# Moving the TensorE-made part of the edge gathers to another group of each turn, spreading its one-hot work over seven groups and giving it one tail group

A Trainium2 kernel in raw Bass, reviewed for correctness before it was run.

## The reference

~~~python
import numpy as np
import jax
import jax.numpy as jnp
def _softmax(x, axis=-1):
    return jax.nn.softmax(x, axis=axis)
def _gelu(x):
    return jax.nn.gelu(x, approximate=True)
def _silu(x):
    return jax.nn.silu(x)
def _sigmoid(x):
    return jax.nn.sigmoid(x)
def _layernorm(x, axis=-1, eps=1e-05):
    m = jnp.mean(x, axis=axis, keepdims=True)
    v = jnp.var(x, axis=axis, keepdims=True)
    return (x - m) / jnp.sqrt(v + eps)
def _scatter_add(tgt, idx, src, axis=0):
    return tgt.at[idx].add(src)
def _segment_sum(src, seg, n):
    return jax.ops.segment_sum(src, seg, n)
kernel_name = 'mk_gnn_resnorm_d1_gnn_r8_0db782'
def setup_inputs(seed: int=0):
    np.random.seed(seed)
    _w = jnp.asarray
    def _rec_inputs():
        import jax
        import jax.numpy as jnp
        _gk = jax.random.key(seed)
        x = -0.0001006 + 1 * jax.random.normal(jax.random.fold_in(_gk, 1), (6250, 96), jnp.float32)
        src = jax.random.randint(jax.random.fold_in(_gk, 2), (100000,), 0, 6250, jnp.int32)
        dst = jax.random.randint(jax.random.fold_in(_gk, 3), (100000,), 0, 6250, jnp.int32)
        _o = jnp.argsort(dst, stable=True)
        src = src[_o]
        dst = dst[_o]
        edge_attr_96 = 5.93493e-05 + 1.00006 * jax.random.normal(jax.random.fold_in(_gk, 11), (100000, 96), jnp.float32)
        return (x, src, dst, edge_attr_96)
    x, src, dst, edge_attr_96 = _rec_inputs()
    def _L0_gnn_setup():
        import jax, jax.numpy as jnp
        import numpy as np
        N_NODES = 6250
        N_EDGES = 100000
        IN_DIM = 96
        NUM_HEADS = 8
        HEAD_DIM = IN_DIM // NUM_HEADS
        key = jax.random.key(seed)
        ks = jax.random.split(key, 11)
        s = 1.0 / np.sqrt(IN_DIM)
        return {'x': jax.random.normal(ks[0], (N_NODES, IN_DIM), dtype=jnp.float32), 'edge_index': jax.random.randint(ks[1], (2, N_EDGES), 0, N_NODES, dtype=jnp.int64), 'edge_attr': jax.random.normal(ks[2], (N_EDGES, IN_DIM), dtype=jnp.float32), 'Wq': jax.random.normal(ks[3], (IN_DIM, IN_DIM), dtype=jnp.float32) * s, 'bq': jax.random.normal(ks[4], (IN_DIM,), dtype=jnp.float32) * s, 'Wk': jax.random.normal(ks[5], (IN_DIM, IN_DIM), dtype=jnp.float32) * s, 'bk': jax.random.normal(ks[6], (IN_DIM,), dtype=jnp.float32) * s, 'We': jax.random.normal(ks[7], (IN_DIM, IN_DIM), dtype=jnp.float32) * s, 'be': jax.random.normal(ks[8], (IN_DIM,), dtype=jnp.float32) * s, 'Wv': jax.random.normal(ks[9], (IN_DIM, IN_DIM), dtype=jnp.float32) * s, 'bv': jax.random.normal(ks[10], (IN_DIM,), dtype=jnp.float32) * s}
    _L0_gnn_all = _L0_gnn_setup()
    _L0_gnn_in = {k: v for k, v in _L0_gnn_all.items() if k in ('Wq', 'bq', 'Wk', 'bk', 'We', 'be', 'Wv', 'bv')}
    del _L0_gnn_all
    return {'x': x, 'src': src, 'dst': dst, 'edge_attr_96': edge_attr_96, 'L0_gnn_Wq': _L0_gnn_in['Wq'], 'L0_gnn_bq': _L0_gnn_in['bq'], 'L0_gnn_Wk': _L0_gnn_in['Wk'], 'L0_gnn_bk': _L0_gnn_in['bk'], 'L0_gnn_We': _L0_gnn_in['We'], 'L0_gnn_be': _L0_gnn_in['be'], 'L0_gnn_Wv': _L0_gnn_in['Wv'], 'L0_gnn_bv': _L0_gnn_in['bv']}
def reference(x, src, dst, edge_attr_96, L0_gnn_Wq, L0_gnn_bq, L0_gnn_Wk, L0_gnn_bk, L0_gnn_We, L0_gnn_be, L0_gnn_Wv, L0_gnn_bv):
    import jax
    import jax.numpy as jnp
    def _L0_gnn_ref(x, edge_index, edge_attr, Wq, bq, Wk, bk, We, be, Wv, bv):
        import jax, jax.numpy as jnp
        import numpy as np
        N_NODES = 6250
        N_EDGES = 100000
        IN_DIM = 96
        NUM_HEADS = 8
        HEAD_DIM = IN_DIM // NUM_HEADS
        N = x.shape[0]
        H, D = (NUM_HEADS, HEAD_DIM)
        Q_h = (x @ Wq + bq).reshape(N, H, D)
        K_h = (x @ Wk + bk).reshape(N, H, D)
        V_h = (x @ Wv + bv).reshape(N, H, D)
        E = (edge_attr @ We + be).reshape(-1, H, D)
        src_idx = edge_index[0]
        dst_idx = edge_index[1]
        src = K_h[src_idx]
        dest = Q_h[dst_idx]
        score = src * dest / jnp.sqrt(jnp.asarray(D, x.dtype))
        score = score * E
        score = jnp.exp(jnp.clip(score.sum(-1, keepdims=True), -5.0, 5.0))
        msg = V_h[src_idx] * score
        wV = jax.ops.segment_sum(msg, dst_idx, num_segments=N)
        Z = jax.ops.segment_sum(score, dst_idx, num_segments=N)
        h_out = wV / (Z + 1e-06)
        return h_out.reshape(N, H * D)
    edge_index = jnp.stack([src, dst])
    x = _layernorm(x + _L0_gnn_ref(x, edge_index, edge_attr_96, L0_gnn_Wq, L0_gnn_bq, L0_gnn_Wk, L0_gnn_bk, L0_gnn_We, L0_gnn_be, L0_gnn_Wv, L0_gnn_bv), axis=-1)
    return x
_drawn_inputs = setup_inputs
def setup_inputs(seed=0):
    import zlib
    import numpy as np
    out = dict(_drawn_inputs(seed))
    spreads = {}
    factors = {}
    for name, (base, spread) in spreads.items():
        noise = np.random.default_rng([zlib.crc32(name.encode()), seed]).standard_normal(out[name].shape)
        drawn = base * np.exp(spread * noise) if base else spread * noise
        out[name] = jnp.asarray(drawn.astype(out[name].dtype))
    for name, factor in factors.items():
        out[name] = (out[name] * factor).astype(out[name].dtype)
    return out
~~~

## The kernel before

This version passed the check below.

Parts that the change does not touch are left out, as marked.

~~~python
import concourse.bass as bass
from concourse import mybir
from contextlib import ExitStack
P = 128
N = 6250
E = 100000
D = 96
H = 8
HD = D // H
DA = D + 1
T = 8
GE = T * P
NB = 96
TAIL_TILES = (8, 4, 2)
NG = NB + len(TAIL_TILES)
NW = -(-N // P)
NR = (NW + 1) * P
ML = D + H
EPS_Z = 1e-6
EPS_LN = 1e-5
U = 8
TURNS = NB // U
XG = 4
KV_CHUNKS = (4, 6, 10, 10, 8, 6, 4, 2)
Q_CHUNKS = (10, 10, 10, 10, 5, 5)
OT = NW
QB = 5
QW = 42
QR = 3 * QW
RB = 5
NX = NR + RB * P - P
ZT = 9
T1 = T + 1
BATCH_STEPS = 14
CUT = 5
PK, PT0 = 7, 4
PE_EDGES = (T - PT0) * P
OH, OH_FIRST = 16, 12
XP_CHUNKS = 5
OH_SHARE = (9, 8, 8, 8, 8, 8)
BATCH_PLACES = {(0, 2): (0,), (0, 4): (1,), (1, 0): (2,), (1, 4): (3,), (2, 0): (4,), (2, 2): (5,), (2, 4): (6,),
                (3, 2): (7,), (3, 4): (8,), (4, 2): (9,), (4, 3): (10,), (4, 4): (11,), (4, 5): (12,), (5, 4): (13,)}
LAST_SUMS = (9, 20)
def chunked(sizes):
    return [(sum(sizes[:c]), size) for c, size in enumerate(sizes)]
def lap(r, k, ring):
    return (U // ring) * r + k // ring + 1
def gnn_program(nc, xT, ones, xrows, src, src_group, dst_group, dst_tile, eaT, w_node, w_edge, out):
    f32, bf16, i32 = mybir.dt.float32, mybir.dt.bfloat16, mybir.dt.int32
    ALU, ACT, AX = mybir.AluOpType, mybir.ActivationFunctionType, mybir.AxisListType
    kv_table = nc.dram_tensor("kv_table", (NR, 2 * D), f32, kind="Internal").ap()
    q_table = nc.dram_tensor("q_table", (NR, 3 * D), bf16, kind="Internal").ap()
    rel_table = nc.dram_tensor("rel_table", (NG, GE), bf16, kind="Internal").ap()
    range_table = nc.dram_tensor("range_table", (NG, 5), f32, kind="Internal").ap()
    acc_table = nc.dram_tensor("acc_table", (NX, ML), f32, kind="Internal").ap()
    ctx = ExitStack()
    with ctx:
        def sb(name, shape, dt):
            return ctx.enter_context(nc.sbuf_tensor(name, shape, dt))
        def ps(name, shape, dt):
            return ctx.enter_context(nc.psum_tensor(name, shape, dt))
        sems = []
        def sem(name):
            sems.append(ctx.enter_context(nc.semaphore(name)))
            return sems[-1]
        wn = sb("wn", [DA, 3 * D], f32)
        we = sb("we", [DA, D], f32)
        xt = sb("xt", [P, NR], f32)
        kv = sb("kv", [P, U, T, 2 * D], f32)
        kv_stage = kv[:].rearrange("p s t f -> p (s t) f")[:, 0:NR // P]
        q_parts = sb("q_parts", [P, NR // P, 3, D], bf16)
        q_rest = sb("q_rest", [P, 2, QB, D], f32)
# ... lines 73 to 168 left out
        x_in, x_hi, x_rest, x_mid, x_parts = sem("x_in"), sem("x_hi"), sem("x_rest"), sem("x_mid"), sem("x_parts")
        src_in, src_cast, oh_made, oh_used = sem("src_in"), sem("src_cast"), sem("oh_made"), sem("oh_used")
        picked_up, pconv_mm, pconv_up = sem("picked_up"), sem("pconv_mm"), sem("pconv_up")
        gathers_begun, stores_begun = sem("gathers_begun"), sem("stores_begun")
        def tiles(at):
            return TAIL_TILES[at - NB] if at >= NB else T
        def onehot_of(t):
            return onehot[:, t % OH] if t % OH < OH_FIRST else onehot_more[:, t % OH - OH_FIRST]
        def onehots(k):
            return range(sum(OH_SHARE[:k]), sum(OH_SHARE[:k + 1])) if k < len(OH_SHARE) else range(0)
        def engine_turns(eng, body):
            for k in range(U):
                body(0, k, k)
            with eng.Fori(1, TURNS - 1) as r:
                for k in range(U):
                    body(r, k, U + k)
            for at in range(NB - U, NG + 1):
                body(at // U, at % U, at)
        def edge_pass(first):
            def pooled(at):
                return PT0 if first and U <= at < NB and at % U == PK else tiles(at)
            def load_rel(eng, r, k):
                eng.dma_start(rel[:, k % 4], rel_table[bass.ds(U * r + k, 1), :].broadcast_to([P, GE])
                              ).then_inc(rel_in[k % 4], 16)
            def load_idx(eng, g):
                eng.dma_start(idx[:, g % U], src[g]).then_inc(idx_in[g % U], 16)
            def load_ea(eng, r, k):
                eng.dma_start(ea[0:D, k % 2], eaT[bass.ds(U * r + k, 1)].rearrange("o d e -> (o d) e")
                              ).then_inc(ea_in[k % 2], 16)
            def load_windows(eng, r, k):
                _, bases = nc.values_load_multi_w_load_instructions(
                    qbase_int[0:1, bass.ds(2 * U * r + 2 * k, 2)], engines=[eng.engine], min_val=0, max_val=NR - QW)
                for h in range(2):
                    eng.dma_start(qwin[0:QR, k % 2, h],
                                  q_table[bass.ds(bases[h], QW), :].rearrange("p (s d) -> (p s) d", s=3)
                                  ).then_inc(qwin_in[k % 2], 16)
            with nc.Block() as block:
                @block.sync
                def _(sp):
                    if first:
                        sp.dma_start(wn[:], w_node).then_inc(w_in, 16)
                        for c, (tile, size) in enumerate(chunked(KV_CHUNKS)):
                            cols = slice(tile * P, (tile + size) * P)
                            sp.dma_start(xt[0:D, cols], xT[:, cols]).then_inc(xt_in[c], 16)
                            if c == 0:
                                sp.dma_start(xt[D:DA, :], ones).then_inc(ones_in, 16)
                            if c == 1:
                                sp.dma_start(dstg[:], dst_group).then_inc(dst_in, 16)
                                sp.dma_start(dstp[:], dst_tile).then_inc(dst_in, 16)
                        sp.dma_start(we[:], w_edge).then_inc(we_in, 16)
                        for s in range(2):
                            sp.dma_start(ea[D:DA, s], ones[:, 0:GE]).then_inc(we_in, 16)
                        for c, (tile, size) in enumerate(chunked(KV_CHUNKS)):
                            sp.wait_ge(kv_up, (tile + size) // 2)
# ... lines 223 to 227 left out
                            if c == 2:
                                sp.wait_ge(range_out, 16)
                                sp.dma_start(ranges_all[:].rearrange("p g c -> p (g c)"),
                                             range_table.rearrange("g c -> (g c)").unsqueeze(0)
                                             .broadcast_to([P, NG * 5])).then_inc(range_in, 16)
                    sp.wait_ge(tables_up, 1)
                    sp.dma_start(rel_table, rel_group[:]).then_inc(rel_out, 16)
# ... lines 235 to 240 left out
                    if first:
                        for c, (tile, size) in enumerate(chunked(Q_CHUNKS)):
# ... lines 243 to 245 left out
                            sp.dma_start(q_table[tile * P:(tile + size) * P, :].rearrange("(p t) f -> p t f", p=P),
                                         q_parts[:, tile:tile + size].rearrange("p t s d -> p t (s d)")
                                         ).then_inc(q_out, 16)
                        sp.wait_ge(q_out, 16 * len(Q_CHUNKS))
                    else:
                        first_loads()
                    for g in range(2):
                        load_windows(sp, 0, g)
                    if first:
                        sp.wait_ge(zero_set, 1)
                        sp.dma_start(acc_table.rearrange("(p u t) f -> p u (t f)", p=P, t=ZT),
                                     zeros[:].unsqueeze(1).broadcast_to([P, NX // P // ZT, ZT * ML])
                                     ).then_inc(acc_zeroed, 16)
                        sp.wait_ge(acc_zeroed, 16)
                    def base_of(g):
                        return sp.value_load(base_int[0:1, bass.ds(g, 1)], min_val=0, max_val=NR - P)
                    def batch_out(r):
                        base = sp.value_load(cut_int[0:1, bass.ds(r - 1, 1)], min_val=0, max_val=NR - P)
                        sp.wait_ge(fin_done, r)
                        sp.dma_start(out[bass.ds(base, RB * P), :].rearrange("(p t) d -> p (t d)", p=P),
                                     ob[:].rearrange("p t d -> p (t d)")).then_inc(ob_out, 16)
                    def windows(r, k, at):
                        if at >= NB:
                            return
                        g = U * r + k
                        if first and at == 0:
                            sp.wait_ge(conv_mm, T // 2 * XG)
                            sp.dma_start(x_nodes.rearrange("p t d -> p (t d)"),
                                         xrows[0:NW * P, :].rearrange("(p t) d -> p (t d)", p=P)).then_inc(x_in, 16)
                        if first and k == 3 and at + U < NB:
                            if at >= U:
                                sp.wait_ge(src_cast, r)
                                sp.sem_inc(stores_begun, 1)
                            sp.dma_start(src_wide[:], src_group[bass.ds(U * r + U + PK, 1), PT0 * P:GE]
                                         .broadcast_to([P, PE_EDGES])).then_inc(src_in, 16)
                        base = base_of(g)
                        if at >= 1:
                            sp.wait_ge(acc_out, 16 * g)
                            sp.sem_inc(stores_begun, 1)
                        if first and k == CUT + 1:
                            sp.wait_ge(hb_in, 16 * (r + 1))
                            sp.sem_inc(stores_begun, 1)
                        sp.wait_ge(evac_done, g + 1)
                        sp.dma_start(acc_table[bass.ds(base, P), :], accs[:, k % 4]).then_inc(acc_out, 16)
                        if first and k == CUT + 1 and at >= U:
                            batch_out(r)
                            sp.wait_ge(ob_out, 16 * r)
                            sp.sem_inc(ob_free, 1)
                        if first and k == CUT:
                            base = sp.value_load(cut_int[0:1, bass.ds(r, 1)], min_val=0, max_val=NR - P)
                            if at >= U:
                                sp.wait_ge(batch_steps, BATCH_STEPS * r - BATCH_STEPS + 4)
                                sp.sem_inc(stores_begun, 1)
                            sp.dma_start(xb[:].rearrange("p t d -> p (t d)"),
                                         xrows[bass.ds(base, RB * P), :].rearrange("(p t) d -> p (t d)", p=P)
                                         ).then_inc(xb_in, 16)
                            sp.wait_ge(acc_out, 16 * (g + 1))
# ... lines 303 to 309 left out
                    if first:
                        for n in range(3):
                            sp.dma_start(xlast[:, n], xrows[bass.ds(bases[n], P), :]).then_inc(xlast_in, 16)
                        batch_out(TURNS)
                        sp.wait_ge(ob_out, 16 * TURNS)
                        for n in range(2):
                            sp.wait_ge(last_fin, n + 1)
                            if n == 1:
                                sp.wait_ge(last_out, 16)
                            sp.dma_start(out[bass.ds(bases[n], P), :], outw[:, n]).then_inc(last_out, 16)
                        sp.wait_ge(last_out, 32)
                    sp.wait_ge(acc_out, 16 * NB)
                    if first:
                        sp.wait_ge(last_fin, 3)
                        sp.dma_start(out[bass.ds(bases[2], P), :], outw[:, 2]).then_inc(last_out, 16)
                    sp.wait_ge(evac_done, NB + 1)
                    sp.dma_start(acc_table[bass.ds(bases[2], P), :], accs[:, NB % 4]).then_inc(acc_out, 16)
                    sp.wait_ge(acc_out, 16 * (NB + 1))
                    if first:
                        sp.wait_ge(last_out, 48)
                @block.gpsimd
                def _(pool):
                    if first:
                        nc.gpsimd.iota(node_id[:], pattern=[[0, 1]], base=0, channel_multiplier=1,
                                       allow_small_or_imprecise_dtypes=True).then_inc(ids_made, 1)
                        nc.gpsimd.iota(node_row[:], pattern=[[1, P]], base=0, channel_multiplier=0,
                                       allow_small_or_imprecise_dtypes=True).then_inc(ids_made, 1)
                        nc.gpsimd.iota(node_of[:], pattern=[[1, NW]], base=0, channel_multiplier=NW,
                                       allow_small_or_imprecise_dtypes=True).then_inc(ids_made, 1)
                    def gathers(r, k, at):
                        if at >= NG:
                            return
                        g = U * r + k
                        if at >= U:
                            pool.wait_ge(msg_done, g - U + 1)
                        if first and at == XG:
                            pool.wait_ge(kv_out, 16 * len(KV_CHUNKS))
                        pool.wait_ge(idx_in[k], 16 * (r + 1))
                        pool.sem_inc(gathers_begun, 1)
                        for t in range(pooled(at)):
                            sources = bass.IndirectOffsetOnAxis(ap=idx[:, k, t:t + 1], axis=0)
                            if first and at < XG:
                                pool.indirect_dma_start(xg[:, k, t], None, xrows, sources).then_inc(xg_in[k], 16)
                            else:
                                pool.indirect_dma_start(kv[:, k, t], None, kv_table, sources
                                                        ).then_inc(kv_in[k], 16)
                    engine_turns(pool, gathers)
                    for s in range(U):
                        groups = len(range(s, NG, U)) - (1 if first and s < XG else 0)
                        missing = (T - TAIL_TILES[s]) if s < len(TAIL_TILES) else 0
                        if first and s == PK:
                            missing = (T - PT0) * (TURNS - 1)
                        pool.wait_ge(kv_in[s], 16 * (T * groups - missing))
                    if first:
                        for s in range(XG):
                            pool.wait_ge(xg_in[s], 16 * T)
                    nc.gpsimd.dma_reset()
                @block.tensor
                def _(pe):
# ... lines 369 to 397 left out
                    def to_edges_q(r, k, at):
# ... lines 399 to 401 left out
                        if at >= 1:
                            pe.wait_ge(qk_done, g)
                        for t in range(tiles(at)):
                            last = nc.tensor.matmul(
                                psQ[:, t % 2, t // 2 * D:(t // 2 + 1) * D],
# ... lines 407 to 409 left out
                    def to_edges_e(r, k, at):
                        g = U * r + k
                        pe.wait_ge(ea_in[k % 2], 16 * lap(r, k, 2))
                        if at >= 1:
                            pe.wait_ge(qke_done, g)
                        for t in range(tiles(at)):
                            last = nc.tensor.matmul(
                                psE[:, t % 2, t // 2 * D:(t // 2 + 1) * D],
                                ea[:, k % 2, t * P:(t + 1) * P], we[:], start=True, stop=True)
                        last.then_inc(e_done, 1)
                    def pick_nodes(r, k):
                        if k == 0:
                            pe.wait_ge(pconv_up, 2 * r - 1)
                        for t in onehots(k):
                            pe.wait_ge(oh_made, NW * r - NW + t + 1)
                            for s in range(3):
                                last = nc.tensor.matmul(ps_pick[0:D, 0:PE_EDGES], q_parts[:, t, s], onehot_of(t),
                                                        start=(t == 0 and s == 0), stop=(t == NW - 1 and s == 2))
                            last.then_inc(oh_used, 1)
                    def convert_picked(r, half):
                        if half == 0:
                            pe.wait_ge(picked_up, r)
                        else:
                            pe.wait_ge(pconv_up, 2 * r)
                        for j in range(2):
                            last = nc.tensor.matmul(ps_pick[:, j * 2 * D:(j + 1) * 2 * D],
                                                    x_edges[:, (2 * half + j) * P:(2 * half + j + 1) * P],
                                                    wn[:, 0:2 * D], start=True, stop=True)
                        last.then_inc(pconv_mm, 1)
                    def products(r, k, at):
                        g = U * r + k
                        picks = first and U <= at < NB
                        if at + 1 < NG:
                            if picks and k == PK - 1:
                                convert_picked(r, 0)
                            to_edges_q(r, k + 1, at + 1)
                            to_edges_e(r, k + 1, at + 1)
                            if picks and k == PK - 1:
                                convert_picked(r, 1)
                        if at < NG:
                            s = k % 2
                            pe.wait_ge(place_done, g + 1)
                            pe.wait_ge(wt_done, g + 1)
                            if 1 <= at <= NB:
                                pe.wait_ge(evac_done, g)
                            pe.wait_ge(msg_done, g + 1)
                            for t in range(tiles(at)):
                                opens, closes = t == 0 and at <= NB, t == tiles(at) - 1
                                closes = closes and (at == 0 or at == NG - 1)
                                last = nc.tensor.matmul(psA[:, 0:ML], place[:, s, t], msg[:, s, t],
                                                        start=opens, stop=closes)
                            if 1 <= at <= NB:
                                last = nc.tensor.matmul(psA[:, 0:ML], place[:, s, T], accs[:, (k - 1) % 4],
                                                        start=False, stop=(at < NB))
                            last.then_inc(sum_done, 1)
                        if picks and k < len(OH_SHARE):
                            pick_nodes(r, k)
                        if first and at == U - 1:
                            pe.wait_ge(x_parts, XP_CHUNKS)
                            pe.sem_inc(oh_used, 1)
                    if first:
                        pe.wait_ge(ids_up, 2)
                        for n in range(2 * XG):
# ... lines 473 to 479 left out
                        def convert(g):
                            turned_x = xt[0:DA, g * GE:(g + 1) * GE]
                            for b in range(T // 2):
                                n = T // 2 * g + b
# ... lines 484 to 502 left out
                def _(act):
# ... lines 504 to 532 left out
                    if first:
# ... lines 534 to 537 left out
                        for g in range(XG):
                            load_idx(act, U + g)
                        act.wait_ge(kv_out, 16 * len(KV_CHUNKS))
                        for n in range(T // 2 * XG):
                            act.wait_ge(conv_mm, n + 1)
                            nc.scalar.activation(
                                kv[:, 2 * n // T, 2 * n % T:2 * n % T + 2],
                                conv_banks[n % 2][:, 0:4 * D].rearrange("p (j f) -> p j f", j=2), ACT.Copy
                            ).then_inc(conv_up, 1)
                        act.wait_ge(conv_up, T // 2 * XG)
                    def x_chunk(tensor, c):
                        each = -(-NW // XP_CHUNKS)
                        return tensor[:, c * each:min(c * each + each, NW)]
                    def leading_x(c):
                        if c == 0:
                            act.wait_ge(q_out, 16 * len(Q_CHUNKS))
                            act.wait_ge(x_in, 16)
                        nc.scalar.activation(x_chunk(q_parts, c)[:, :, 0], x_chunk(x_nodes, c), ACT.Copy
                                             ).then_inc(x_hi, 1)
                    def middle_x(c):
                        act.wait_ge(x_rest, c + 1)
                        nc.scalar.activation(x_chunk(q_parts, c)[:, :, 1], x_chunk(x_nodes, c), ACT.Copy
                                             ).then_inc(x_mid, 1)
                    def keep_picked(r, half):
                        act.wait_ge(pconv_mm, 2 * r - 1 + half)
                        nc.scalar.activation(
                            kv[:, PK, PT0 + 2 * half:PT0 + 2 * half + 2],
                            ps_pick[:, 0:4 * D].rearrange("p (j f) -> p j f", j=2), ACT.Copy).then_inc(pconv_up, 1)
                    def batch_square(r):
                        act.wait_ge(batch_steps, BATCH_STEPS * r - BATCH_STEPS + 7)
                        nc.scalar.activation(y2[:], yb[:], ACT.Square).then_inc(squared, 1)
                    def batch_rstd(r):
                        act.wait_ge(batch_steps, BATCH_STEPS * r - BATCH_STEPS + 9)
# ... lines 571 to 580 left out
                    def weights(r, k, at):
                        g = U * r + k
                        if first and 2 <= at < 2 + XP_CHUNKS:
                            leading_x(at - 2)
                        if first and 3 <= at < 3 + XP_CHUNKS:
                            middle_x(at - 3)
                        if first and U <= at < NB and k == PK - 1:
                            act.wait_ge(oh_used, NW * r + 1)
                            nc.scalar.activation(x_edges[0:D], ps_pick[0:D, 0:PE_EDGES], ACT.Copy).then_inc(picked_up, 1)
                        if first and at == NB:
                            batch_square(r)
                            batch_rstd(r)
                        if first and at == NB + 1:
                            last_rstd(0, 2)
                        if 1 <= at <= NB:
                            if at >= 5:
                                act.wait_ge(acc_out, 16 * (g - 4))
                            act.wait_ge(sum_done, g)
                            nc.scalar.activation(accs[:, (k - 1) % 4], psA[:, 0:ML], ACT.Copy
                                                 ).then_inc(evac_done, 1)
                        if first and U <= at < NB:
                            if k == 3:
                                batch_square(r)
                            if k == 4:
                                batch_rstd(r)
                        if at < NG:
                            act.wait_ge(clip_done, g + 1)
                            if at >= 1:
                                act.wait_ge(msg_done, g)
                            nt = tiles(at)
                            nc.scalar.activation(ps_wt[:, 0:nt * H], clipped[:, k % 2, 0:nt * H], ACT.Exp
                                                 ).then_inc(exp_done, 1)
                            if at >= 2:
                                act.wait_ge(sum_done, g - 1)
                            nc.scalar.activation(msg[:, k % 2, 0:nt, D:ML],
                                                 clipped[:, k % 2, 0:nt * H].rearrange("p (t h) -> p t h", t=nt),
                                                 ACT.Exp).then_inc(wt_done, 1)
                            if first and U <= at < NB and k == PK - 1:
                                keep_picked(r, 0)
                                keep_picked(r, 1)
                        if at + 3 < NG:
                            load_rel(act, r, k + 3)
                        if at + 2 < NG:
                            load_ea(act, r, k + 2)
                            load_windows(act, r, k + 2)
                        if at + U < NG and not (first and at < XG):
                            act.dma_start(idx[:, k], src[bass.ds(g + U, 1)].rearrange("o p t -> (o p) t")
                                          ).then_inc(idx_in[k], 16)
                    act.sem_inc(pconv_up, 1)
                    engine_turns(act, weights)
                    if first:
# ... lines 632 to 636 left out
                def _(dve):
# ... lines 638 to 642 left out
                    if first:
                        dve.wait_ge(ids_made, 3)
                        nc.vector.tensor_copy(ps_ids, node_row[:]).then_inc(ids_up, 1)
                        nc.vector.tensor_scalar(identity[:], node_row[:], node_id[:], None, ALU.is_equal
                                                ).then_inc(ids_up, 1)
                        nc.vector.memset(zeros[:], 0.0).then_inc(zero_set, 1)
                        dve.wait_ge(dst_in, 32)
                        halves = dstg[:].rearrange("g (h e) -> g h e", h=2)
# ... lines 651 to 748 left out
                    def make_place(r, k, at):
                        g = U * r + k
                        np_ = T1 if at <= NB else tiles(at)
                        if at >= 2:
                            dve.wait_ge(sum_done, g - 1)
                        nc.vector.tensor_tensor(
                            place[:, k % 2, 0:np_], ps_ids.unsqueeze(1).broadcast_to([P, np_, P]),
                            rel_tile[:, bass.ds(g * T1, np_)].unsqueeze(2).broadcast_to([P, np_, P]),
                            ALU.is_equal).then_inc(place_done, 1)
                    def x_chunk(tensor, c):
                        each = -(-NW // XP_CHUNKS)
                        return tensor[:, c * each:min(c * each + each, NW)]
                    def rest_x(c):
                        dve.wait_ge(x_hi, c + 1)
                        nc.vector.tensor_tensor(x_chunk(x_nodes, c), x_chunk(x_nodes, c), x_chunk(q_parts, c)[:, :, 0],
                                                ALU.subtract).then_inc(x_rest, 1)
                    def last_x(c):
                        dve.wait_ge(x_mid, c + 1)
                        nc.vector.tensor_tensor(x_chunk(q_parts, c)[:, :, 2], x_chunk(x_nodes, c),
                                                x_chunk(q_parts, c)[:, :, 1], ALU.subtract).then_inc(x_parts, 1)
                    def make_onehots(r, k):
                        if k == 0:
                            dve.wait_ge(oh_used, NW * r - NW + 1)
                            dve.wait_ge(src_in, 16 * r)
                            nc.vector.tensor_copy(src_short[:], src_wide[:]).then_inc(src_cast, 1)
                            dve.wait_ge(src_cast, r)
                        for t in onehots(k):
                            if t >= OH:
                                dve.wait_ge(oh_used, NW * r - NW + t - OH + 2)
                            nc.vector.tensor_scalar(onehot_of(t), src_short[:], node_of[:, t:t + 1], None,
                                                    ALU.is_equal).then_inc(oh_made, 1)
                    def batch_step(n, r):
                        if n == 0:
                            dve.wait_ge(hb_in, 16 * r)
                        else:
                            dve.wait_ge(batch_steps, BATCH_STEPS * r - BATCH_STEPS + n)
                        yh = yb[:].rearrange("p t (h d) -> p t h d", h=H)
# ... lines 786 to 861 left out
                    def arithmetic(r, k, at):
                        if at == NG:
                            return
                        g = U * r + k
                        s = k % 2
                        nt = tiles(at)
                        def between(place):
                            if not first or not U <= at < NB:
                                return
                            for n in BATCH_PLACES.get((k, place), ()):
                                batch_step(n, r)
                        if first and at == NB:
                            for n in range(7, BATCH_STEPS):
                                batch_step(n, r)
                        if first and U <= at < NB and k < len(OH_SHARE):
                            make_onehots(r, k)
                        dve.wait_ge(q_done, g + 1)
                        if at >= 1:
                            dve.wait_ge(qke_done, g)
                        if first and at < XG:
                            dve.wait_ge(conv_up, T // 2 * (k + 1))
                        else:
                            fills = r if first and k < XG else r + 1
                            if first and k == PK and at >= U:
                                dve.wait_ge(kv_in[k], 16 * (PT0 * r + T))
                                dve.wait_ge(pconv_up, 2 * r + 1)
                            else:
                                dve.wait_ge(kv_in[k], 16 * (T * fills - (T - nt)))
                        by_bank = dict(b=2, t=nt // 2)
                        nc.vector.tensor_tensor(
                            qk[:, 0:nt].rearrange("p (t b) d -> p b t d", **by_bank),
                            psQ[:, :, 0:nt // 2 * D].rearrange("p b (t d) -> p b t d", d=D),
                            kv[:, k, 0:nt, 0:D].rearrange("p (t b) d -> p b t d", **by_bank),
                            ALU.mult).then_inc(qk_done, 1)
                        dve.wait_ge(e_done, g + 1)
# ... lines 897 to 923 left out
                        nc.vector.tensor_tensor(
                            msg[:, s, 0:nt, 0:D].rearrange("p t (h d) -> p t h d", h=H),
                            kv[:, k, 0:nt, D:2 * D].rearrange("p t (h d) -> p t h d", h=H),
                            ps_wt[:, 0:nt * H].rearrange("p (t h) -> p t h", t=nt).unsqueeze(3)
                            .broadcast_to([P, nt, H, HD]), ALU.mult).then_inc(msg_done, 1)
                        between(4)
                        if at + 2 < NG:
# ... lines 931 to 954 left out
        def all_outputs():
# ... lines 956 to 963 left out
            with nc.Block() as block:
                @block.sync
                def _(sp):
                    sp.dma_start(hsum, acc_table[0:NW * P, :].rearrange("(p t) f -> p t f", p=P)).then_inc(w_in, 16)
                    sp.dma_start(xr, xrows[0:NW * P, :].rearrange("(p t) f -> p t f", p=P)).then_inc(we_in, 16)
                    sp.wait_ge(fin_done, 1)
                    sp.dma_start(out[0:NW * P, :].rearrange("(p t) f -> p t f", p=P), y).then_inc(kv_out, 16)
                    sp.wait_ge(kv_out, 16)
                @block.scalar
# ... lines 973 to 1013 left out
def kernel(x, src, dst, edge_attr_96, L0_gnn_Wq, L0_gnn_bq, L0_gnn_Wk, L0_gnn_bk, L0_gnn_We, L0_gnn_be,
           L0_gnn_Wv, L0_gnn_bv):
    import numpy as np
    import concourse.bacc as bacc
    from concourse.bass_utils import run_bass_kernel_spmd
    x, src, dst, ea = (np.asarray(a) for a in (x, src, dst, edge_attr_96))
    wq, bq, wk, bk, we, be, wv, bv = (np.asarray(a) for a in (
        L0_gnn_Wq, L0_gnn_bq, L0_gnn_Wk, L0_gnn_bk, L0_gnn_We, L0_gnn_be, L0_gnn_Wv, L0_gnn_bv))
    xT = np.zeros((D, NR), x.dtype)
    xT[:, :N] = x.T
    xrows = np.zeros((NX, D), x.dtype)
    xrows[:N] = x
    src_pad = np.zeros((NG, GE), src.dtype)
    dst_pad = np.full((NG, GE), N, dst.dtype)
    ea_pad = np.zeros((NG, GE, D), ea.dtype)
    first_edge = 0
    for g in range(NG):
        held = min((TAIL_TILES[g - NB] if g >= NB else T) * P, E - first_edge)
        src_pad[g, :held] = src[first_edge:first_edge + held]
        dst_pad[g, :held] = dst[first_edge:first_edge + held]
        ea_pad[g, :held] = ea[first_edge:first_edge + held]
        first_edge += held
    arrays = {
        "xT": xT,
        "ones": np.ones((1, NR), x.dtype),
        "xrows": xrows,
        "src": np.ascontiguousarray(src_pad.reshape(NG, T, P).transpose(0, 2, 1)),
        "src_group": src_pad,
        "dst_group": dst_pad,
        "dst_tile": np.ascontiguousarray(dst_pad.reshape(NG * T, P).T),
        "eaT": np.ascontiguousarray(ea_pad.transpose(0, 2, 1)),
        "w_node": np.concatenate([np.concatenate([wk, wv, wq], 1), np.concatenate([bk, bv, bq])[None]], 0),
        "w_edge": np.concatenate([we, be[None]], 0),
    }
    nc = bacc.Bacc("TRN2", target_bir_lowering=False, num_devices=1)
    args = [nc.dram_tensor(n, a.shape, mybir.dt.from_np(a.dtype), kind="ExternalInput").ap()
            for n, a in arrays.items()]
    out = nc.dram_tensor("out", (NX, D), mybir.dt.float32, kind="ExternalOutput").ap()
    gnn_program(nc, *args, out)
    r = run_bass_kernel_spmd(nc, [arrays], core_ids=[0])
    return r.results[0]["out"][:N]
~~~

## The change

In each turn of eight groups, one group takes part of its K/V rows from one-hot matmuls instead of Pool gathers. The change moves that group from slot 7 to slot 1 of the following turn. The one-hots and picks are spread evenly, seven at each of k = 1 to 7, and the conversion runs at k = 0 of the next turn. The four tiles of tail group 97 are also made this way. The first two turns are unrolled, and a compact `src_picked` table supplies the source ids.

~~~diff
--- before.py
+++ after.py
@@ -32,21 +32,21 @@
 ZT = 9
 T1 = T + 1
 BATCH_STEPS = 14
 CUT = 5
-PK, PT0 = 7, 4
+PK, PT0 = 1, 4
 PE_EDGES = (T - PT0) * P
-OH, OH_FIRST = 16, 12
+OH, OH_FIRST = 14, 12
 XP_CHUNKS = 5
-OH_SHARE = (9, 8, 8, 8, 8, 8)
+OH_SHARE = 7
 BATCH_PLACES = {(0, 2): (0,), (0, 4): (1,), (1, 0): (2,), (1, 4): (3,), (2, 0): (4,), (2, 2): (5,), (2, 4): (6,),
                 (3, 2): (7,), (3, 4): (8,), (4, 2): (9,), (4, 3): (10,), (4, 4): (11,), (4, 5): (12,), (5, 4): (13,)}
 LAST_SUMS = (9, 20)
 def chunked(sizes):
     return [(sum(sizes[:c]), size) for c, size in enumerate(sizes)]
 def lap(r, k, ring):
     return (U // ring) * r + k // ring + 1
-def gnn_program(nc, xT, ones, xrows, src, src_group, dst_group, dst_tile, eaT, w_node, w_edge, out):
+def gnn_program(nc, xT, ones, xrows, src, src_picked, dst_group, dst_tile, eaT, w_node, w_edge, out):
     f32, bf16, i32 = mybir.dt.float32, mybir.dt.bfloat16, mybir.dt.int32
     ALU, ACT, AX = mybir.AluOpType, mybir.ActivationFunctionType, mybir.AxisListType
     kv_table = nc.dram_tensor("kv_table", (NR, 2 * D), f32, kind="Internal").ap()
     q_table = nc.dram_tensor("q_table", (NR, 3 * D), bf16, kind="Internal").ap()
@@ -174,20 +174,22 @@
             return TAIL_TILES[at - NB] if at >= NB else T
         def onehot_of(t):
             return onehot[:, t % OH] if t % OH < OH_FIRST else onehot_more[:, t % OH - OH_FIRST]
         def onehots(k):
-            return range(sum(OH_SHARE[:k]), sum(OH_SHARE[:k + 1])) if k < len(OH_SHARE) else range(0)
+            return range(OH_SHARE * (k - 1), OH_SHARE * k)
         def engine_turns(eng, body):
-            for k in range(U):
-                body(0, k, k)
-            with eng.Fori(1, TURNS - 1) as r:
+            for at in range(2 * U):
+                body(at // U, at % U, at)
+            with eng.Fori(2, TURNS - 1) as r:
                 for k in range(U):
-                    body(r, k, U + k)
+                    body(r, k, 2 * U + k)
             for at in range(NB - U, NG + 1):
                 body(at // U, at % U, at)
         def edge_pass(first):
             def pooled(at):
-                return PT0 if first and U <= at < NB and at % U == PK else tiles(at)
+                if not first or at < 2 * U or at % U != PK:
+                    return tiles(at)
+                return PT0 if at < NB else 0
             def load_rel(eng, r, k):
                 eng.dma_start(rel[:, k % 4], rel_table[bass.ds(U * r + k, 1), :].broadcast_to([P, GE])
                               ).then_inc(rel_in[k % 4], 16)
             def load_idx(eng, g):
@@ -275,10 +277,10 @@
                         if first and k == 3 and at + U < NB:
                             if at >= U:
                                 sp.wait_ge(src_cast, r)
                                 sp.sem_inc(stores_begun, 1)
-                            sp.dma_start(src_wide[:], src_group[bass.ds(U * r + U + PK, 1), PT0 * P:GE]
-                                         .broadcast_to([P, PE_EDGES])).then_inc(src_in, 16)
+                            sp.dma_start(src_wide[:], src_picked[bass.ds(r + 1, 1), :].broadcast_to([P, PE_EDGES])
+                                         ).then_inc(src_in, 16)
                         base = base_of(g)
                         if at >= 1:
                             sp.wait_ge(acc_out, 16 * g)
                             sp.sem_inc(stores_begun, 1)
@@ -336,9 +338,9 @@
                                        allow_small_or_imprecise_dtypes=True).then_inc(ids_made, 1)
                         nc.gpsimd.iota(node_of[:], pattern=[[1, NW]], base=0, channel_multiplier=NW,
                                        allow_small_or_imprecise_dtypes=True).then_inc(ids_made, 1)
                     def gathers(r, k, at):
-                        if at >= NG:
+                        if at >= NG or pooled(at) == 0:
                             return
                         g = U * r + k
                         if at >= U:
                             pool.wait_ge(msg_done, g - U + 1)
@@ -357,9 +359,9 @@
                     for s in range(U):
                         groups = len(range(s, NG, U)) - (1 if first and s < XG else 0)
                         missing = (T - TAIL_TILES[s]) if s < len(TAIL_TILES) else 0
                         if first and s == PK:
-                            missing = (T - PT0) * (TURNS - 1)
+                            missing = T * groups - T - PT0 * (TURNS - 2)
                         pool.wait_ge(kv_in[s], 16 * (T * groups - missing))
                     if first:
                         for s in range(XG):
                             pool.wait_ge(xg_in[s], 16 * T)
@@ -417,9 +419,9 @@
                                 psE[:, t % 2, t // 2 * D:(t // 2 + 1) * D],
                                 ea[:, k % 2, t * P:(t + 1) * P], we[:], start=True, stop=True)
                         last.then_inc(e_done, 1)
                     def pick_nodes(r, k):
-                        if k == 0:
+                        if k == 1:
                             pe.wait_ge(pconv_up, 2 * r - 1)
                         for t in onehots(k):
                             pe.wait_ge(oh_made, NW * r - NW + t + 1)
                             for s in range(3):
@@ -427,26 +429,29 @@
                                                         start=(t == 0 and s == 0), stop=(t == NW - 1 and s == 2))
                             last.then_inc(oh_used, 1)
                     def convert_picked(r, half):
                         if half == 0:
-                            pe.wait_ge(picked_up, r)
+                            pe.wait_ge(picked_up, r - 1)
                         else:
-                            pe.wait_ge(pconv_up, 2 * r)
+                            pe.wait_ge(pconv_up, 2 * r - 2)
                         for j in range(2):
                             last = nc.tensor.matmul(ps_pick[:, j * 2 * D:(j + 1) * 2 * D],
                                                     x_edges[:, (2 * half + j) * P:(2 * half + j + 1) * P],
                                                     wn[:, 0:2 * D], start=True, stop=True)
                         last.then_inc(pconv_mm, 1)
                     def products(r, k, at):
                         g = U * r + k
-                        picks = first and U <= at < NB
+                        converts = first and k == 0 and 2 * U <= at <= NB
+                        if converts:
+                            convert_picked(r, 0)
                         if at + 1 < NG:
-                            if picks and k == PK - 1:
-                                convert_picked(r, 0)
                             to_edges_q(r, k + 1, at + 1)
+                        if converts:
+                            convert_picked(r, 1)
+                        if at + 1 < NG:
                             to_edges_e(r, k + 1, at + 1)
-                            if picks and k == PK - 1:
-                                convert_picked(r, 1)
+                        if first and k >= 1 and U <= at < NB:
+                            pick_nodes(r, k)
                         if at < NG:
                             s = k % 2
                             pe.wait_ge(place_done, g + 1)
                             pe.wait_ge(wt_done, g + 1)
@@ -461,10 +466,8 @@
                             if 1 <= at <= NB:
                                 last = nc.tensor.matmul(psA[:, 0:ML], place[:, s, T], accs[:, (k - 1) % 4],
                                                         start=False, stop=(at < NB))
                             last.then_inc(sum_done, 1)
-                        if picks and k < len(OH_SHARE):
-                            pick_nodes(r, k)
                         if first and at == U - 1:
                             pe.wait_ge(x_parts, XP_CHUNKS)
                             pe.sem_inc(oh_used, 1)
                     if first:
@@ -557,12 +560,13 @@
                     def middle_x(c):
                         act.wait_ge(x_rest, c + 1)
                         nc.scalar.activation(x_chunk(q_parts, c)[:, :, 1], x_chunk(x_nodes, c), ACT.Copy
                                              ).then_inc(x_mid, 1)
-                    def keep_picked(r, half):
-                        act.wait_ge(pconv_mm, 2 * r - 1 + half)
+                    def keep_picked(r, half, at):
+                        act.wait_ge(pconv_mm, 2 * r - 3 + half)
+                        t0 = (PT0 if at < NB else 0) + 2 * half
                         nc.scalar.activation(
-                            kv[:, PK, PT0 + 2 * half:PT0 + 2 * half + 2],
+                            kv[:, PK, t0:t0 + 2],
                             ps_pick[:, 0:4 * D].rearrange("p (j f) -> p j f", j=2), ACT.Copy).then_inc(pconv_up, 1)
                     def batch_square(r):
                         act.wait_ge(batch_steps, BATCH_STEPS * r - BATCH_STEPS + 7)
                         nc.scalar.activation(y2[:], yb[:], ACT.Square).then_inc(squared, 1)
@@ -583,10 +587,11 @@
                         if first and 2 <= at < 2 + XP_CHUNKS:
                             leading_x(at - 2)
                         if first and 3 <= at < 3 + XP_CHUNKS:
                             middle_x(at - 3)
-                        if first and U <= at < NB and k == PK - 1:
-                            act.wait_ge(oh_used, NW * r + 1)
+                        converts = first and k == 0 and 2 * U <= at <= NB
+                        if converts:
+                            act.wait_ge(oh_used, NW * r - NW + 1)
                             nc.scalar.activation(x_edges[0:D], ps_pick[0:D, 0:PE_EDGES], ACT.Copy).then_inc(picked_up, 1)
                         if first and at == NB:
                             batch_square(r)
                             batch_rstd(r)
@@ -597,8 +602,11 @@
                                 act.wait_ge(acc_out, 16 * (g - 4))
                             act.wait_ge(sum_done, g)
                             nc.scalar.activation(accs[:, (k - 1) % 4], psA[:, 0:ML], ACT.Copy
                                                  ).then_inc(evac_done, 1)
+                        if converts:
+                            keep_picked(r, 0, at)
+                            keep_picked(r, 1, at)
                         if first and U <= at < NB:
                             if k == 3:
                                 batch_square(r)
                             if k == 4:
@@ -614,11 +622,8 @@
                                 act.wait_ge(sum_done, g - 1)
                             nc.scalar.activation(msg[:, k % 2, 0:nt, D:ML],
                                                  clipped[:, k % 2, 0:nt * H].rearrange("p (t h) -> p t h", t=nt),
                                                  ACT.Exp).then_inc(wt_done, 1)
-                            if first and U <= at < NB and k == PK - 1:
-                                keep_picked(r, 0)
-                                keep_picked(r, 1)
                         if at + 3 < NG:
                             load_rel(act, r, k + 3)
                         if at + 2 < NG:
                             load_ea(act, r, k + 2)
@@ -766,9 +771,9 @@
                         dve.wait_ge(x_mid, c + 1)
                         nc.vector.tensor_tensor(x_chunk(q_parts, c)[:, :, 2], x_chunk(x_nodes, c),
                                                 x_chunk(q_parts, c)[:, :, 1], ALU.subtract).then_inc(x_parts, 1)
                     def make_onehots(r, k):
-                        if k == 0:
+                        if k == 1:
                             dve.wait_ge(oh_used, NW * r - NW + 1)
                             dve.wait_ge(src_in, 16 * r)
                             nc.vector.tensor_copy(src_short[:], src_wide[:]).then_inc(src_cast, 1)
                             dve.wait_ge(src_cast, r)
@@ -872,20 +877,21 @@
                                 batch_step(n, r)
                         if first and at == NB:
                             for n in range(7, BATCH_STEPS):
                                 batch_step(n, r)
-                        if first and U <= at < NB and k < len(OH_SHARE):
+                        if first and U <= at < NB and k >= 1:
                             make_onehots(r, k)
                         dve.wait_ge(q_done, g + 1)
                         if at >= 1:
                             dve.wait_ge(qke_done, g)
                         if first and at < XG:
                             dve.wait_ge(conv_up, T // 2 * (k + 1))
                         else:
                             fills = r if first and k < XG else r + 1
-                            if first and k == PK and at >= U:
-                                dve.wait_ge(kv_in[k], 16 * (PT0 * r + T))
-                                dve.wait_ge(pconv_up, 2 * r + 1)
+                            if first and k == PK and at >= 2 * U:
+                                if at < NB:
+                                    dve.wait_ge(kv_in[k], 16 * (PT0 * r + T - PT0))
+                                dve.wait_ge(pconv_up, 2 * r - 1)
                             else:
                                 dve.wait_ge(kv_in[k], 16 * (T * fills - (T - nt)))
                         by_bank = dict(b=2, t=nt // 2)
                         nc.vector.tensor_tensor(
@@ -1032,14 +1038,18 @@
         src_pad[g, :held] = src[first_edge:first_edge + held]
         dst_pad[g, :held] = dst[first_edge:first_edge + held]
         ea_pad[g, :held] = ea[first_edge:first_edge + held]
         first_edge += held
+    src_picked = np.zeros((TURNS, PE_EDGES), src.dtype)
+    for r in range(TURNS):
+        g = U * (r + 1) + PK
+        src_picked[r] = src_pad[g, :PE_EDGES] if g >= NB else src_pad[g, PT0 * P:]
     arrays = {
         "xT": xT,
         "ones": np.ones((1, NR), x.dtype),
         "xrows": xrows,
         "src": np.ascontiguousarray(src_pad.reshape(NG, T, P).transpose(0, 2, 1)),
-        "src_group": src_pad,
+        "src_picked": src_picked,
         "dst_group": dst_pad,
         "dst_tile": np.ascontiguousarray(dst_pad.reshape(NG * T, P).T),
         "eaT": np.ascontiguousarray(ea_pad.transpose(0, 2, 1)),
         "w_node": np.concatenate([np.concatenate([wk, wv, wq], 1), np.concatenate([bk, bv, bq])[None]], 0),
~~~

## The check

The check is the build for the chip, then a run in the instruction-level simulator with its race detector on. The run must end, and the outputs must be finite and agree with the reference within bounds. The ways it can end:

A. it passes
B. a data race: two accesses to the same memory (SBUF, PSUM or DRAM) that nothing orders, a PSUM bank conflict among them
C. a semaphore race: a wait that different increments can meet, or an increment or clear that is not ordered with a wait and can change what the wait sees
D. deadlock or hang: instructions wait on each other for ever, whether the build finds the cycle, the simulator stops, or the run times out
E. NaN or inf turns up in an output or on the way
F. wrong values: finite, but they differ from the reference by more than the check allows
G. a read of memory that was never written or still holds another tile's data, or an access out of bounds
H. the build refuses the kernel: no space, an operand or instruction that the hardware rules do not allow, or a check of the builder such as low-precision accumulation
I. the chip stops the program with an error

## The review, before the run

**Source ids.** SP loads `src_picked[r + 1]` at k = 3 of turns 0 to 10. Row r' describes group 8(r'+1)+1, so turn r' = 1..11 picks for groups 17..97. Row 11 takes `src_pad[97, :512]`, which matches `tiles(97)` = 4. `make_onehots` waits `src_in` 16·r at k = 1. The next load waits `src_cast` r. Safe.

**One-hot ring.** `oh_used` starts at 1 and gains 49 per turn, since 7·7 = NW. At k = 1 DVE waits 49(r-1)+1, which means every earlier pick is done. For t ≥ 14 it waits 49(r-1)+t-12, which is pick t-14 done. Those picks ran in `products(r, k-2)`, which needs only older DVE work. Indices 12 and 13 map to `onehot_more` 0 and 1. Safe.

**`ps_pick` and `x_edges`.**
- ACT copies the picks at (r, 0) after `oh_used` 49(r-1)+1, and `picked_up` becomes r-1. `convert_picked(r, 0)` waits exactly that.
- `pconv_mm` is 2r-3 and 2r-2 after the two halves, as `keep_picked` waits.
- `pconv_up` starts at 1. Half 1 waits 2r-2, which is half 0 evacuated. The next picks and DVE wait 2r-1.
- At r = 12 the values are 11, 21, 22, 22 and 23, and the increments reach all of them.
- `x_edges` is rewritten only after ACT has waited for the previous half 1.

**`kv[:, 1]`.** ACT's write at (r, 0) follows `sum_done` 8r. PE reached that after `msg_done` of every group of turn r-1, so the old readers are finished. DVE had waited for the old gathers. New gathers fill tiles 0..3 and ACT fills 4..7. For group 97 Pool returns early and ACT fills 0..3.

**`kv_in[1]`.** Group 1 used `xg`, group 9 adds 8 tiles and groups 17..89 add 4 each. After turn r the count is 4r+4, equal to `PT0 * r + T - PT0`. Group 9 takes the ordinary branch with fills = 1. Pool's last wait has groups = 12 and missing = 48, hence 48 tiles: 8 + 10·4. Safe.

**Deadlock.** In `weights(r, 0)` ACT now blocks on `keep_picked(r, 1)` before its Exp.
- PE issues that half after `to_edges_q(r, 1)`, which waits `qk_done` of (r, 0).
- That DVE multiply needs queries and gathers from earlier work and nothing from the later part of `weights(r, 0)`.
- Query windows for (r, 1) were requested in `weights(r-1, 7)`. The hidden selector code sits under `if at + 2 < NG`, which suggests it is built two groups ahead.
- At group 96 DVE first runs batch steps 7..13. ACT's `batch_square` and `batch_rstd` come before `keep_picked`, so there is no cycle.
- PE's earlier `pick_nodes` needs one-hots made before the `qk_done` it has already waited for.

**Loop split.** The trips are 0..15, then r = 2..10, then 88..99. Each group is visited once. The representative `at` = 16..23 gives each guard its correct constant value.

**PSUM banks.** `start` on t = 0 opens the accumulation, and no conversion writes `ps_pick` until t = 48 has stopped. By the PSUM page of the Trainium skill, a later `start` in the bank clears written bits but not data, so the two conversion matmuls per half may share it.

**Numerics.** The three-part bf16 x, the one-hots and the fp32 conversion with the bias row are unchanged. Row layout p·49+t agrees with `node_of`.

**Least trust.** ACT still loads `idx[:, 1]` for group 97 at group 89, and Pool no longer waits for it because `gathers` returns first.
- The write follows the gathers of group 89 through `clip_done`, and nothing reads the result.
- It would matter if a clear of `idx_in[1]` or a second pass ran without ordering against that DMA. Sorted uniform destinations make a second pass unlikely.
- The later life of `x_edges` and `ps_pick`, now until group 96, would conflict only if an omitted declaration shared their space with tail buffers. Nothing shown does so.

Chances: A 78%, B 5%, C 5%, D 5%, E 1%, F 2%, G 2%, H 2%, I 0%.

Forecast: A

## The result

The version passed the check. It also gave the right result on a Trainium2 chip.

## An earlier try

An earlier version of this change deadlocked:

~~~text
DeadlockException: Deadlock detected!
simulate(): machine quiescent with 21 timeline(s) still parked — deadlock:
  core 0 I-12936: parked on SemWait { wait: SyncWait { sync_type: semaphore, id: 163, ant_name: Some("evac_done"), wait_mode: sem_ge_reg, wait_value: None, wait_reg: Some("SP_tmp_558") }, receive_overhead_ns: 0 }
  core 0 I-1512: parked on SemWait { wait: SyncWait { sync_type: semaphore, id: 183, ant_name: Some("msg_done"), wait_mode: sem_ge_reg, wait_value: None, wait_reg: Some("Pool_tmp_1508") }, receive_overhead_ns: 8 }
  core 0 I-3029: parked on DeviceAcquire { device: Engine { engine: PE, component: WAIT_STAGE }, role: OTHER, parts: DeviceParts { mask: 65535, mode: 0 } }
  core 0 I-3029: parked on SemWait { wait: SyncWait { sync_type: semaphore, id: 179, ant_name: Some("qk_done"), wait_mode: sem_ge_reg, wait_value: None, wait_reg: Some("PE_tmp_2974") }, receive_overhead_ns: 29 }
  core 0 I-3030: parked on DeviceAcquire { device: Engine { engine: PE, component: WAIT_STAGE }, role: OTHER, parts: DeviceParts { mask: 65535, mode: 0 } }
[cut]
~~~

From that version to this one:

~~~diff
--- before.py
+++ after.py
@@ -354,19 +354,19 @@
                                 pool.indirect_dma_start(xg[:, k, t], None, xrows, sources).then_inc(xg_in[k], 16)
                             else:
                                 pool.indirect_dma_start(kv[:, k, t], None, kv_table, sources
                                                         ).then_inc(kv_in[k], 16)
                     engine_turns(pool, gathers)
                     for s in range(U):
                         groups = len(range(s, NG, U)) - (1 if first and s < XG else 0)
                         missing = (T - TAIL_TILES[s]) if s < len(TAIL_TILES) else 0
                         if first and s == PK:
-                            missing = (T - PT0) * (TURNS - 2) + T
+                            missing = T * groups - T - PT0 * (TURNS - 2)
                         pool.wait_ge(kv_in[s], 16 * (T * groups - missing))
                     if first:
                         for s in range(XG):
                             pool.wait_ge(xg_in[s], 16 * T)
                     nc.gpsimd.dma_reset()
                 @block.tensor
                 def _(pe):
                     if first:
                         pe.wait_ge(w_in, 16)
@@ -883,19 +883,19 @@
                         dve.wait_ge(q_done, g + 1)
                         if at >= 1:
                             dve.wait_ge(qke_done, g)
                         if first and at < XG:
                             dve.wait_ge(conv_up, T // 2 * (k + 1))
                         else:
                             fills = r if first and k < XG else r + 1
                             if first and k == PK and at >= 2 * U:
                                 if at < NB:
-                                    dve.wait_ge(kv_in[k], 16 * (PT0 * r + 2 * T - PT0))
+                                    dve.wait_ge(kv_in[k], 16 * (PT0 * r + T - PT0))
                                 dve.wait_ge(pconv_up, 2 * r - 1)
                             else:
                                 dve.wait_ge(kv_in[k], 16 * (T * fills - (T - nt)))
                         by_bank = dict(b=2, t=nt // 2)
                         nc.vector.tensor_tensor(
                             qk[:, 0:nt].rearrange("p (t b) d -> p b t d", **by_bank),
                             psQ[:, :, 0:nt // 2 * D].rearrange("p b (t d) -> p b t d", d=D),
                             kv[:, k, 0:nt, 0:D].rearrange("p (t b) d -> p b t d", **by_bank),
                             ALU.mult).then_inc(qk_done, 1)
~~~

## Which parts matter

Each of these was run through the same check:

- the change without its part at lines 361 to 448 (from `missing = (T - PT0) * (TURNS - 1)`) of the kernel before: deadlocked ("DeadlockException: Deadlock detected! / simulate(): machine quiescent with 14 timeline(s) still parked — deadlock: /   core 0 I-12216: parked on SemWait { wait: SyncWait { sync_type: semaphore, id: 163, ant_name: Some("evac_done"), wait_mode: sem_ge_imm, wait_value: Some(9), wait_reg: None }, receive_overhead_ns: 0 }")

## Why

**The count on `kv_in[1]`.** This number has to be exact, and the earlier try shows what one too high does.
- Slot 1 is below `XG`, so group 1 gathers into `xg` and raises `xg_in`. Group 9 adds 8 tiles to `kv_in[1]`, and groups 17, 25, … add `PT0` = 4 each.
- Through group 8r+1 the count is 8 + 4(r-1) = 4r+4 tiles. The line `dve.wait_ge(kv_in[k], 16 * (PT0 * r + T - PT0))` asks for exactly that.
- The earlier try asked for `PT0 * r + 2 * T - PT0`, which is 4r+12. That is eight tiles more, as if group 1 had counted.
- At r = 2 it wanted 320 while only 192 could arrive.

In DVE order, that wait stands before the group 17 multiply (`qk_done`) and message (`msg_done`). In Pool order, `pool.wait_ge(msg_done, g - U + 1)` stands before the slot's next gathers. Those belong to group 25 and need `msg_done` 18, which is group 17's own message. So DVE waits for Pool and Pool waits for DVE.

The printed parks on `msg_done` (Pool) and `qk_done` (PE) with register values fit this. The DVE line itself is not printed in the cut text.

The other hunk of that repair changes no number. `(T - PT0) * (TURNS - 2) + T` and `T * groups - T - PT0 * (TURNS - 2)` are both 48, so Pool's last wait was already 12·8 - 48 = 48 tiles. The DVE wait alone cured the hang.

**PE's conversion must move one turn later, as ACT's did.** The run without lines 361 to 448 shows this.
- With `PK` = 1, the old `k == PK - 1` puts the conversion at k = 0 already from group 8. There `pe.wait_ge(picked_up, r)` wants 1.
- In PE order this stands before the sum of group 8, which makes `sum_done` 9.
- In ACT order the first `picked_up` stands under `2 * U <= at`, at group 16, behind the wait for `sum_done` 9.
- PE waits for ACT and ACT for PE, so `evac_done` stops at 8. A wait for 9 is the printed park, and SP's `sp.wait_ge(evac_done, g + 1)` at group 8 is such a wait.

The shipped lines wait for `picked_up` r-1 and run only when `2 * U <= at <= NB`. The run removes several PE lines together, the new call of `pick_nodes` among them, and Pool's new `missing` with them, so it does not show which others are needed.

**`ps_pick` handover.** Half 0 waits `picked_up` r-1, half 1 waits `pconv_up` 2r-2, and the next picks wait 2r-1. `pconv_up` starts at 1 and gains 2 per turn from r = 2, so every value is reached and none early. A conversion wait one lower could let PE overwrite the bank before ACT has read it (not run).

**ACT order at group 96.** `batch_square` and `batch_rstd` come before `keep_picked`. Half 1 of the conversion follows `to_edges_q(r, 1)`, which needs DVE's group 96 multiply, and that stands behind batch steps 7 to 13. If one of those steps waits for `batch_rstd`, as seems natural, putting `keep_picked` beside the `x_edges` copy would close a cycle. This was not run, and those waits are in lines left out.

**Loop constants.** Two unrolled turns make the loop's stand-in `at` 16 to 23, so `2 * U` guards hold their true value on every trip. With the old 8 to 15, `pooled` would gather eight tiles in group 17 (not run).

**Tail and one-hots.** Row 11 of `src_picked` holds group 97's 512 sources. Pool skips that group, and DVE waits for `pconv_up` 23 in place of `kv_in[1]`. Seven one-hots in seven groups make `NW` = 49.

The evidence does not say how much slack the other waits have.

## On a chip

The version also gave the right result on a Trainium2 chip, so what stays open includes other timings and other inputs than those met there. The Trainium skill's PSUM page says that the chip does not arbitrate two engines on one bank and quadrant, so the `ps_pick` handover rests on the semaphore waits in the code. No count of chip runs is shown.

## The review in hindsight

The forecast was right. The step that decided it was "Group 1 used `xg`, group 9 adds 8 tiles and groups 17..89 add 4 each", leading to 4r+4. The earlier try had that number wrong by eight tiles and hung. The check of `picked_up` as r-1, `pconv_mm` as 2r-3 and 2r-2, and `pconv_up` as 2r-2 and 2r-1 covered the conversion waits that the left-out run put back, the first of which hung it.

The place of least trust was badly chosen. The review gave it to the unused `idx[:, 1]` load for group 97, which no printed failure involves. The two places that did fail in nearby versions were the exact `kv_in[1]` wait and the one-turn shift of the conversion.

"so there is no cycle" at group 96 also leaned on batch steps whose waits are in omitted lines. The printed order of ACT's calls supports it but does not finish the proof.

## What to carry to other kernels

When work moves to another slot of a ring, count again every increment that slot's semaphore gets, first laps included. Here slot 1's first group raised a different semaphore, and a wait eight tiles too high hung the machine. When a producer moves one turn later, recount every consumer's wait and recheck its guard, and check that the consumer does not stand in front of work the producer needs.
